# A change to a kernel

A Trainium2 kernel in raw Bass. Each change is traced through the code before it is run; then its result is given, and at the end why.

## The inputs

From the reference program:

~~~python
kernel_name = 'mk_xattn_seq_d4_seqx_r4_88f8f2'
~~~

The reference program's inputs, by name, type and shape:

~~~text
x: float32 [32, 128, 1024]
ctx_4096: float32 [32, 128, 1024]
mask_Bx1x4096_ff1: float32 [32, 1, 1024]
L0_xattn_W_in: float32 [384, 128]
L0_xattn_b_in: float32 [384]
L0_xattn_W_out: float32 [128, 128]
L0_xattn_b_out: float32 [128]
L1_xattn_Wq: float32 [1024, 1024]
L1_xattn_Aq: float32 [1024, 16]
L1_xattn_Bq: float32 [16, 1024]
L1_xattn_Wk: float32 [1024, 256]
L1_xattn_Ak: float32 [1024, 16]
L1_xattn_Bk: float32 [16, 256]
L1_xattn_Wv: float32 [1024, 256]
L1_xattn_Av: float32 [1024, 16]
L1_xattn_Bv: float32 [16, 256]
L1_xattn_Wo: float32 [1024, 1024]
L1_xattn_Ao: float32 [1024, 16]
L1_xattn_Bo: float32 [16, 1024]
L2_xattn_W_in: float32 [384, 128]
L2_xattn_b_in: float32 [384]
L2_xattn_W_out: float32 [128, 128]
L2_xattn_b_out: float32 [128]
L3_xattn_W1: float32 [6, 6]
L3_xattn_g1: float32 [6]
L3_xattn_b1: float32 [6]
L3_xattn_W2: float32 [3, 6]
L3_xattn_g2: float32 [3]
L3_xattn_b2: float32 [3]
L3_xattn_W3: float32 [1, 3]
L3_xattn_g3: float32 [1]
L3_xattn_b3: float32 [1]
~~~

## The kernel

This version passes the check below. Parts that the changes do not touch are left out, as marked.

~~~python
import numpy as np
import concourse.bass as bass
from concourse import mybir
from contextlib import ExitStack
B, C, T = 32, 128, 1024
H0, CHUNK = 8, 64
D0 = C // H0
NH, NKV = 32, 8
HD = T // NH
R = 16
LORA = 32.0 / 16.0
KNN = 30
# ... lines 13 to 28 left out
def program(nc, x_in, ctx_in, mask_in, w_in, b_qkv, w_out, wq, wk, wv, wo, at, bq, bk, bv, bo,
# ... lines 30 to 36 left out
    GR = P
# ... lines 38 to 40 left out
    COLS = PARTS * PCOLS
    CW = 512
    NCH = COLS // CW
    PCH = PCOLS // CW
    stack = ExitStack()
    with stack:
        def sb(name, shape, dt=f32):
            return stack.enter_context(nc.sbuf_tensor(name, shape, dt))
        def sem(name):
            return stack.enter_context(nc.semaphore(name))
# ... lines 51 to 85 left out
        S = [S01[:, n * T:(n + 1) * T] for n in range(2)]
# ... lines 87 to 137 left out
        neg_part = con[96:102, 239:240]
        iota64 = con[:, 243:307]
        xxcol = sb("xxcol", [P, NT])
        mx = [sb(f"mx{n}", [P, 16]) for n in range(2)]
        sm = [sb(f"sm{n}", [P, 16]) for n in range(2)]
        bst = sb("bst", [P, 2, 6])
        mv = sb("mv", [P, 2])
        std = sb("std", [P, 1])
        rstd, drop = sb("rstd", [P, 1]), sb("drop", [P, 1])
        small = sb("small", [P, 20])
        att_mx = mb[:, 0:NB * NT]
        LROWS = [slice(64 * r, 64 * r + R) for r in range(2)]
        loraA = [reg[rows, 0:3072] for rows in LROWS]
        loraO = [kexp[rows, 0:1024] for rows in LROWS]
        loraB = [gat[rows, 0:2560] for rows in LROWS]
        def pb(name, n):
            return stack.enter_context(nc.psum_tensor(name, [P, 512 * n], f32))
        SC = [pb("SCA", 2), pb("SCB", 2)]
        TP = pb("TP", 2)
        PD = pb("PD", 1)
        MISC = pb("MISC", 1)
        w_ld, lora_ps, lora_done, bo_ps, prep_done = (sem(n) for n in (
            "w_ld", "lora_ps", "lora_done", "bo_ps", "prep_done"))
        lora_ld = sem("lora_ld")
        w1_ld = [sem(f"w1_ld{n}") for n in range(4)]
        ctx_ld, x_ld, mask_ld, x3_st, table_st, sph_st = (sem(n) for n in (
            "ctx_ld", "x_ld", "mask_ld", "x3_st", "table_st", "sph_st"))
        idx_read, gather_step, gather_ready, split_ready, split_evac, lo_st, id_st, oh_done, nb_ready, nb_used = (
            sem(n) for n in ("idx_read", "gather_step", "gather_ready", "split_ready", "split_evac", "lo_st", "id_st",
                             "oh_done", "nb_ready", "nb_used"))
        oh_ld = [sem(f"oh_ld{n}") for n in range(NOH)]
        ctxT_ready, xx_ready, pd_ready, q_ready, k_ready, v_ready, v1_ready, hT_ready = (sem(n) for n in (
            "ctxT_ready", "xx_ready", "pd_ready", "q_ready", "k_ready", "v_ready", "v1_ready", "hT_ready"))
        scores_ready, probsT_ready, av_ready, oproj_ready, x3T_ready = (sem(n) for n in (
            "scores_ready", "probsT_ready", "av_ready", "oproj_ready", "x3T_ready"))
        sq_done, xx_evac, ctxT_evac, pd_evac, q_evac, k_evac, v1_evac, hT_evac = (sem(n) for n in (
            "sq_done", "xx_evac", "ctxT_evac", "pd_evac", "q_evac", "k_evac", "v1_evac", "hT_evac"))
        kexp_done, exp_done, et_evac, ot_evac, std_done, tab_done, sqrt_done, atan_done = (sem(n) for n in (
            "kexp_done", "exp_done", "et_evac", "ot_evac", "std_done", "tab_done", "sqrt_done", "atan_done"))
        hm_ready, norm_done, ot_ready = (sem(n) for n in ("hm_ready", "norm_done", "ot_ready"))
        pick_step = sem("pick_step")
        proj_evac, sum_done, blend_step = (sem(n) for n in ("proj_evac", "sum_done", "blend_step"))
        scale_done = sem("scale_done")
        search_step = [sem(f"search_step{n}") for n in range(2)]
        pair_ready, pair_evac, k1_done, res_done, ahead_ld = (sem(n) for n in (
            "pair_ready", "pair_evac", "k1_done", "res_done", "ahead_ld"))
        dve_step, v2_evac, front_done, topk_done, oproj_used, xl_done, var_done = (sem(n) for n in (
            "dve_step", "v2_evac", "front_done", "topk_done", "oproj_used", "xl_done", "var_done"))
        xx_step, xx_parts = sem("xx_step"), sem("xx_parts")
        bias_ready, side_ready = sem("bias_ready"), sem("side_ready")
        own_saved, rel_done, sq_in, atan_in, sph_done, crd_done = (sem(n) for n in (
            "own_saved", "rel_done", "sq_in", "atan_in", "sph_done", "crd_done"))
        rel_step, side_step, turn_step, div_in, div_done = (sem(n) for n in (
            "rel_step", "side_step", "turn_step", "div_in", "div_done"))
# ... lines 192 to 199 stand in the diff
        chunk_ready, wt_done, fin_ready, out_done = (sem(n) for n in (
            "chunk_ready", "wt_done", "fin_ready", "out_done"))
        idl_ld, x3T_ld, x3_ld, out_st = ([sem(f"{w}{n}") for n in range(2)] for w in (
            "idl_ld", "x3T_ld", "x3_ld", "out_st"))
        chan = lambda rows, n, width: arena[0:rows, bass.ds(n * width, width)]
        hstat = reg[:, 0:2 * 6 * NCH].rearrange("p (j n) -> p j n", j=2)
        MK = kexp[:, 0:mlp_k.shape[1]]
        o = 0
        k1 = MK[0:GR, o:o + 5 * 2 * GR].rearrange("p (a n) -> p a n", a=5); o += 5 * 2 * GR
        k2 = MK[0:GR, o:o + 2 * GR].rearrange("p (h n) -> p h n", h=2); o += 2 * GR
        k3 = MK[0:GR, o:o + G]; o += G
        group_mean = MK[0:GR, o:o + GR]; o += GR
        all_mean = MK[0:G, o:o + P]; o += P
        g1, b1, g2, b2, g3, b3 = (MK[:, o + a:o + b] for a, b in ((0, 2), (2, 4), (4, 5), (5, 6), (6, 7), (7, 8)))
        L1w = ET[0:GR, 0:2 * GR]
        act2 = [S[0], S[1], pd[0]]
        att = arena[:, 0:TOTAL]
        att_part = lambda q: att[:, q * GB * PAIRS:(q + 1) * GB * PAIRS]
        def load_part(eng, q):
            for a in range(2):
                eng.dma_start(arena[64 * a:64 * a + HR, q * PCOLS:(q + 1) * PCOLS],
                              sph_dram[q, a, :, :, :, :, :].rearrange("c f g p w -> (c f g) (p w)")).then_inc(part_ld[q], 16)
        LV, HV = 16, 64
        UC = 64
        free = arena[:, B * PAIRS:]
        BD = [free[0:GROWS, n * UC * 64:(n + 1) * UC * 64].rearrange("r (h p j l) -> r h p j l", h=2, p=32, l=LV)
              for n in range(2)]
        WT = [w.rearrange("p (l c j) -> p l c j", l=LV, j=4) for w in (free[:, 8192:12288], reg[:, 0:4096])]
        X3D = [w.rearrange("p (l c) -> p l c", l=LV) for w in (free[:, 12288:14336], kexp[:, :])]
        A1 = [gat[0:GROWS, n * 2048:(n + 1) * 2048].rearrange("r (h p c) -> r h p c", h=2, p=16) for n in range(2)]
        BA = [w[0:GROWS, :].rearrange("r (c l) -> r c l", l=LV) for w in (S01, pd01)]
        ob = [X1[:, :], ET[:, :]]
        x3b = [ctx, X0]
        idl = [ctxT[:, :, :].rearrange("p t c -> p (t c)")[0:GROWS, n * 256:(n + 1) * 256] for n in range(2)]
        Ltmp = ctxT[:, :, :].rearrange("p t c -> p (t c)")[0:GROWS, 512:768]
        Lf = [maskT[0:GROWS, n * 256:(n + 1) * 256] for n in range(2)]
        Hf = [maskT[0:GROWS, 512 + n * 256:768 + n * 256] for n in range(2)]
        attn = [OT[:, n * PAIRS:(n + 1) * PAIRS].rearrange("p (t k) -> p t k", t=NT) for n in range(2)]
        attT = [TP[0:GROWS, n * 512:n * 512 + 256] for n in range(2)]
        FIN = [PD, MISC]
        hmv = small[:, 0:4].rearrange("p (j s) -> p j s", j=2)
        stat, mean, tstd, dev = (small[:, o:o + 2] for o in (4, 6, 8, 10))
        gain, shift = small[:, 12:16], small[:, 16:20]
        def roots(act, i):
            act.wait_ge(sq_in, i + 1)
            nc.scalar.activation(roots_of, roots_of, ACT.Sqrt)
            nc.scalar.activation(hyp, hyp, ACT.Sqrt)
            nc.scalar.activation(rel_x, rel_x, ACT.Abs).then_inc(sqrt_done, 1)
        def angles(act, i):
            act.wait_ge(atan_in, i + 1)
            nc.scalar.activation(sph[:, 1:3, :], sph[:, 1:3, :], ACT.Arctan).then_inc(atan_done, 1)
        BLK = stack.enter_context(nc.Block())
        waited = sem("waited")
        def settle(eng):
            eng.sem_inc(waited, 1)
# ... lines 255 to 261 left out
        def _(sp):
# ... lines 263 to 302 left out
            with sp.Fori(0, NB // 2) as pair:
# ... lines 304 to 319 left out
            for q in range(PARTS):
                sp.wait_ge(l3_seen, (q + 1) * PCH // 2)
# ... lines 322 to 344 left out
            with sp.Fori(0, NB // 2 - 1) as pair:
# ... lines 346 to 356 left out
        def _(pool):
# ... lines 358 to 366 left out
            pool.sem_inc(idx_read, 1)
# ... lines 368 to 397 left out
            def sides(i, part=None):
# ... lines 399 to 421 left out
                if part in (None, 3):
# ... lines 423 to 425 left out
                    pool.sem_inc(sq_in, 1)
            def tangents(i, part=None):
# ... lines 428 to 443 left out
                if part in (None, 1):
# ... lines 445 to 449 left out
                    pool.sem_inc(atan_in, 1)
# ... lines 451 to 480 left out
            pool.sem_inc(sph_done, 1)
# ... lines 482 to 554 left out
            with pool.Fori(0, NB // 2) as pair:
# ... lines 556 to 564 left out
            pool.sem_inc(lh_done, 2)
# ... lines 566 to 581 left out
            with pool.Fori(0, NB // 2) as pair:
# ... lines 583 to 585 left out
        def _(pe):
            mm = nc.tensor.matmul
            pe.wait_ge(lora_ld, 16 * 12)
            for n, (W, kc, w) in enumerate(WCHUNKS):
                if n >= 2:
                    pe.wait_ge(lora_done, n - 1)
                for c in range(0, w, 512):
                    r = c // 512 if w > 512 else n % 2
                    last = mm(SC[n % 2][:, c:min(c + 512, w)], A_OF[r][id(W)][:, kc * P:(kc + 1) * P],
# ... lines 595 to 651 left out
            pe.sem_inc(nb_ready, NOH)
            pe.sem_inc(scores_ready, 1)
            pe.sem_inc(av_ready, 2)
            def rounds(i):
                def keys(s):
# ... lines 657 to 660 left out
                    for h in range(2):
                        last = mm(SC[1][:, h * 512:(h + 1) * 512], WL[s][:, 128:256], ctx[:, h * 512:(h + 1) * 512],
                                  start=True, stop=True)
                    last.then_inc(k_ready, 1)
                def queries(s):
# ... lines 666 to 669 left out
                    for h in range(2):
                        last = mm(SC[0][:, h * 512:(h + 1) * 512], WL[s][:, 0:128], ctx[:, h * 512:(h + 1) * 512],
                                  start=True, stop=True)
                    last.then_inc(q_ready, 1)
                def chunk_values(s):
                    pe.wait_ge(*((proj_evac, i * 2 + 1) if s else (oproj_used, i + 1)))
                    own = WL[s][:, 256:384].rearrange("p (q e d) -> p q e d", e=2, d=D0)
                    for n in range(T // CHUNK):
                        for h in range(2):
                            last = mm(TP[64 * h:64 * h + 64, n * 64:(n + 1) * 64],
                                      ctx[:, n * CHUNK:(n + 1) * CHUNK], own[:, :, h, :], start=True, stop=True)
                    last.then_inc(v_ready, 1)
                def turn_context():
                    pe.wait_ge(v2_evac, i * 2 + 1)
                    for t in range(NT):
                        last = nc.tensor.transpose(TP[:, t * P:(t + 1) * P], ctx[:, t * P:(t + 1) * P], ident)
                    last.then_inc(ctxT_ready, 1)
                def turn_hidden():
                    pe.wait_ge(v2_evac, i * 2 + 2)
                    pe.wait_ge(xl_done, i * 2 + 2)
                    for kc in range(KC):
                        last = nc.tensor.transpose(TP[:, kc * P:(kc + 1) * P], X1[:, kc * P:(kc + 1) * P], ident)
                    last.then_inc(hT_ready, 1)
                def full_keys():
                    pe.wait_ge(ctxT_evac, i + 1)
                    pe.wait_ge(et_evac, i * 24 + 12)
                    for c in range(2):
                        for kc in range(KC):
                            last = mm(SC[1][:, c * P:(c + 1) * P], Wk[:, kc, c * P:(c + 1) * P], ctxT[:, kc, :],
                                      start=(kc == 0), stop=(kc == KC - 1))
                    last.then_inc(k_ready, 1)
                def full_values():
                    pe.wait_ge(ctxT_evac, i + 1)
                    pe.wait_ge(et_evac, i * 24 + 12)
                    for kc in range(KC):
                        last = mm(SC[1][:, 512:768], ctxT[:, kc, :], Wv[:, kc, :], start=(kc == 0), stop=(kc == KC - 1))
# ... lines 706 to 714 left out
                def scores(s, g):
                    pe.wait_ge(et_evac, i * 24 + 8 * s + 2 * g + 2)
                    if s == 2:
# ... lines 718 to 720 left out
                        for b in range(2):
                            c = 2 * g + b
                            for half in range(2):
                                rows, o = slice(64 * half, 64 * half + 64), half * 512 + b * 256
                                last = mm(SC[g % 2][:, o:o + 256], q1[rows, c * P:(c + 1) * P],
# ... lines 726 to 736 left out
                    bias = mbias[:, g * 128:(g + 1) * 128].rearrange("p (b k) -> p b k", b=2)
                    for half in range(2):
                        mm(SC[g % 2][:, half * 512:(half + 1) * 512], side[:, :],
                           bias.unsqueeze(2).broadcast_to([6, 2, 4, CHUNK]), start=True, stop=False)
                    wide = kexp[:, (g % 2) * T:(g % 2 + 1) * T].rearrange("p (h t) -> p h t", h=4)
                    for j in range(4):
                        for half in range(2):
                            k = j ^ half
                            c, o, rows = 4 * g + k, half * 512 + (j // 2) * 256, slice(64 * half, 64 * half + 64)
                            last = mm(SC[g % 2][64 * (k % 2):64 * (k % 2) + 64, o:o + 256],
# ... lines 747 to 750 left out
                def turn_probs(s, h):
                    pe.wait_ge(exp_done, i * 24 + 8 * s + h + 1)
                    for j in range(4):
                        o = h % 2 * 512 + j * P
                        last = nc.tensor.transpose(SC[h // 2 % 2][:, o:o + P], S[h // 2 % 2][:, o:o + P], ident)
                    last.then_inc(probsT_ready, 1)
                def weigh(s, h):
# ... lines 758 to 770 left out
                    for b in range(2):
                        if s == 2:
                            c = 2 * g + b
                            for j in (2 * bank, 2 * bank + 1):
                                o = bank * 512 + b * 256 + j % 2 * P
                                d = base + (4 * b + j) * (HD + 1)
                                last = mm(TP[:, d:d + HD + 1], ET[:, o:o + P],
                                          V1[:, c // 4 * 4 + j, :], start=True, stop=True)
                            continue
                        for pair in (2 * bank, 2 * bank + 1):
                            for half in range(2):
                                o = bank * 512 + b * 256 + pair % 2 * P + 64 * half
                                d = base + (4 * b + pair) * 2 * VW
                                last = mm(TP[64 * half:64 * half + 64, d:d + 2 * VW],
# ... lines 785 to 788 left out
                def outputs(n):
                    pe.wait_ge(norm_done, i * 12 + n + 1)
                    for b in range(2):
                        o = n % 2 * 512 + b * P
                        last = nc.tensor.transpose(TP[:, o:o + P], on[n % 2][:, b * P:(b + 1) * P], ident)
                    last.then_inc(ot_ready, 1)
                def project(s):
                    pe.wait_ge(ot_evac, i * 12 + 4 * s + 4)
                    for h in range(2):
                        last = mm(TP[:, h * 512:(h + 1) * 512], WL[s][:, 384:512], OT[:, h * 512:(h + 1) * 512],
                                  start=True, stop=True)
                    last.then_inc(oproj_ready, 1)
                def project_full(h):
                    pe.wait_ge(ot_evac, i * 12 + 12)
                    pe.wait_ge(et_evac, i * 24 + 26)
                    for c in range(KC):
                        last = mm(SC[0][:, h * 512:(h + 1) * 512], OT[:, c * P:(c + 1) * P],
# ... lines 806 to 903 left out
                turn_probs(2, 2)
                turn_probs(2, 3)
                weigh(2, 0)
                weigh(2, 1)
                weigh(2, 2)
                turn_probs(2, 4)
                weigh(2, 3)
                scores(2, 3)
                outputs(8)
                outputs(9)
                distance(i, 7, 1, (pd_evac, i * 16 + 15))
                fill(i, 10, MISC)
                turn_probs(2, 5)
                turn_probs(2, 6)
                norms(i + 1, 0, (pd_evac, i * 16 + 16))
                turn_probs(2, 7)
                weigh(2, 4)
                weigh(2, 5)
                weigh(2, 6)
                weigh(2, 7)
                norms(i + 1, 1, (xx_evac, i * 3 + 4))
                fill(i, 11, MISC)
                outputs(10)
                outputs(11)
                norms(i + 1, 2, (xx_evac, i * 3 + 5))
                project_full(0)
                project_full(1)
                distance(i + 1, 0, 0, (xx_evac, i * 3 + 6))
                distance(i + 1, 0, 1, (pd_evac, i * 16 + 17))
            with pe.Fori(0, NB // 2) as pair:
                for u in range(2):
                    rounds(pair * 2 + u)
            pe.wait_ge(pd_evac, NB * 16 + 2)
            x3_half(NB, 0)
            x3_half(NB, 1, (tab_done, NB * 2 + 1))
            split(NB)
            pe.wait_ge(split_evac, NB + 1)
            pe.wait_ge(tab_done, NB * 2 + 2)
            def first_layer(n, u):
                for h in range(2):
                    for a in range(2):
                        rows, o = slice(64 * a, 64 * a + HR), 64 * a
                        last = mm(SC[u][o:o + 64, h * CW:(h + 1) * CW], L1w[rows, h * GR + 64 * a:h * GR + 64 * a + 64],
                                  arena[rows, n * CW:(n + 1) * CW], start=True, stop=True)
                last.then_inc(l1_ready, 1)
            pe.wait_ge(coef_done, 1)
            pe.wait_ge(part_ld[0], 32)
            for n in range(PCH):
                if n >= AHEAD:
                    fill(NB, n - AHEAD, (MISC, PD)[(n - AHEAD) % 2], 1)
                pe.wait_ge(l1_seen, n + 1)
                first_layer(n, n % 2)
            for n in range(PCH - AHEAD, GROUPS):
                fill(NB, n, (MISC, PD)[n % 2], 1)
# ... lines 958 to 963 stand in the diff
                        last = mm(TP[64 * a:64 * a + 64, u * CW:(u + 1) * CW], k2[rows, h, 64 * a:64 * a + 64],
                                  S[u][rows, h * CW:(h + 1) * CW], start=(h == 0), stop=(h == 1))
                last.then_inc(l2_ready, 1)
            def norm_sums(l):
                for n in range(2):
                    pe.wait_ge(stat_in, 2 * l + n + 1)
                    if l < 2:
                        w = 2 - l
                        mm(PD[0:GR, 0:w], group_mean, stat[0:GR, 0:w], start=True, stop=True).then_inc(stat_ps, 1)
                    else:
                        mm(PD[:, 0:1], all_mean, stat[0:G, 0:1], start=True, stop=True).then_inc(stat_ps, 1)
            pe.sem_inc(l2_ready, 2)
            pe.sem_inc(l3_ready, 3)
            for q in range(1, PARTS):
                pe.wait_ge(part_ld[q], 32)
                for n in range(q * PCH, (q + 1) * PCH):
                    pe.wait_ge(l1_seen, n + 1)
                    first_layer(n, n % 2)
            norm_sums(0)
            pe.wait_ge(coef_done, 2)
            first_layer(0, 0)
            for n in range(NCH - 1):
                pe.wait_ge(h1_lin, n + 2)
                first_layer(n + 1, (n + 1) % 2)
                second_layer(n, n % 2)
            second_layer(NCH - 1, 1)
            norm_sums(1)
            with pe.Fori(0, PARTS) as i:
                for u in range(PCH // 2):
                    n = i * (PCH // 2) + u
                    pe.wait_ge(a2_done, n + 1)
                    pe.wait_ge(h3_done, n + 1)
                    for h in range(2):
                        last = mm(SC[u % 2][0:G, h * CW:(h + 1) * CW], k3, act2[u % 3][0:GR, h * CW:(h + 1) * CW],
                                  start=True, stop=True)
                    last.then_inc(l3_ready, 1)
            norm_sums(2)
            def transposes(i, par):
                pe.wait_ge(attn_done, i + 1)
                pe.wait_ge(ba_done, i * 2 + 2)
                for half in range(2):
                    last = nc.tensor.transpose(attT[par][:, half * P:(half + 1) * P],
                                               attn[par][:, 4 * half:4 * half + 4, :].rearrange("p t k -> p (t k)"), ident)
                last.then_inc(attT_ready, 1)
            def chunk(i, c):
                v = c // 2
                pe.wait_ge(a_done, i * 8 + c + 17)
                if c % 2 == 0:
                    pe.wait_ge(bd_done, i * 4 + v + 5)
                pe.wait_ge(wt_done, i * 8 + c + 1)
                settle(pe)
                for p in range(16):
                    for h in range(2):
                        last = mm(SC[c % 2][64 * h:64 * h + 64, p * 64:(p + 1) * 64], A1[c % 2][:, h, p, :],
# ... lines 1018 to 1059 left out
            pe.sem_inc(attT_ready, 2)
            pe.sem_inc(chunk_ready, 4)
            pe.sem_inc(fin_ready, 4)
# ... lines 1063 to 1065 left out
            with pe.Fori(0, (NB - 4) // 4) as four:
# ... lines 1067 to 1071 left out
        def _(act):
            A = nc.scalar.activation
            act.wait_ge(w_ld, N_WLD)
            for n in range(2):
                A(bqs[:, n:n + 1], bL[:, n, 0:1], ACT.Copy, scale=0.25)
            act.dma_start(ctx[:, :], ctx_in[0, :, :]).then_inc(ctx_ld, 16)
            def norms(b, part, reused=True):
# ... lines 1079 to 1081 left out
                if part < 2:
                    A(xxrow[0:96, part * 512:(part + 1) * 512], PD[0:96, :], ACT.Copy, scale=-0.5).then_inc(xx_evac, 1)
                else:
                    A(xxcol[:, :], PD[:, 0:NT], ACT.Copy).then_inc(xx_evac, 1)
                    act.wait_ge(xx_evac, b * 3 + 3)
            def distance(b, t, h, reused=True):
# ... lines 1088 to 1090 left out
                A(pd[t % 2][:, h * 512:(h + 1) * 512], PD[:, :], ACT.Identity,
                  bias=xxcol[:, t:t + 1], scale=2.0).then_inc(pd_evac, 1)
            def split_evacuate(i):
                act.wait_ge(split_ready, i + 1)
                A(loT[:, :], MISC[0:GROWS, 0:256], ACT.Copy)
                A(idT[:, :], MISC[0:GROWS, 256:512], ACT.Copy).then_inc(split_evac, 1)
            act.wait_ge(ctx_ld, 16)
            A(X0[:, :], ctx[:, :], ACT.Square).then_inc(sq_done, 1)
# ... lines 1099 to 1102 left out
            def x3_half(i, h):
                act.wait_ge(x3T_ready, i * 2 + h + 1)
                A(hT_flat[:, h * 512:(h + 1) * 512], PD[:, :], ACT.Copy).then_inc(tab_done, 1)
            act.sem_inc(et_evac, 4)
            def rounds(i):
                def key_evacuate(s):
# ... lines 1109 to 1111 left out
                    A(kT, SC[1][:, :], ACT.Identity, bias=bL[:, s, 1:2]).then_inc(k_evac, 1)
                    act.wait_ge(k_evac, i * 3 + 2 * s + 1)
                def query_evacuate(s):
# ... lines 1115 to 1117 left out
                    A(q_sb, SC[0][:, :], ACT.Identity, bias=bqs[:, s:s + 1], scale=0.25).then_inc(q_evac, 1)
                def value_evacuate(s):
                    act.wait_ge(v_ready, i * 2 + s + 1)
                    for h in range(2):
                        rows = slice(64 * h, 64 * h + 64)
                        last = A(V2[rows, :, h, 0:D0], TP[rows, :].rearrange("p (c d) -> p c d", d=D0), ACT.Copy)
                    last.then_inc(v2_evac, 1)
                def expand(s, g):
                    act.wait_ge(scores_ready, i * 24 + 1 + max(0, 8 * s + 2 * g - 2))
                    for h in range(4):
                        o = (g % 2) * T + h * 256
                        last = A(kexp[:, o:o + 256], kT[:, g * 256:(g + 1) * 256], ACT.Copy, scale=headmask[:, h:h + 1])
                    last.then_inc(kexp_done, 1)
                def context_evacuate():
# ... lines 1132 to 1134 left out
                    A(ctxT[:, :, :].rearrange("p t c -> p (t c)"), TP[:, :], ACT.Copy).then_inc(ctxT_evac, 1)
                def hidden_evacuate():
                    act.wait_ge(table_st, i * 16 + 16)
                    act.wait_ge(hT_ready, i + 1)
                    A(hT_flat, TP[:, :], ACT.Copy).then_inc(hT_evac, 1)
                def full_key_evacuate():
                    act.wait_ge(k_ready, i * 3 + 2)
                    A(k1_plain, SC[1][:, 0:256], ACT.Copy).then_inc(k_evac, 1)
                    act.wait_ge(k_evac, i * 3 + 2)
                def full_value_evacuate():
                    act.wait_ge(v1_ready, i + 1)
                    A(V1[:, :, 0:HD], SC[1][:, 512:768].rearrange("p (h d) -> p h d", d=HD), ACT.Copy).then_inc(v1_evac, 1)
                def expand_full():
                    act.wait_ge(scores_ready, i * 24 + 15)
                    halves = kexp[:, 0:512].rearrange("p (c j t) -> p c j t", c=2, j=2)
                    for j in range(2):
                        last = A(halves[:, :, j, :], k1_plain.rearrange("p (c t) -> p c t", c=2), ACT.Copy,
                                 scale=pairmask[:, j:j + 1])
                    last.then_inc(k1_done, 1)
                def pair_evacuate(pair):
                    act.wait_ge(pair_ready, i * 4 + pair + 1)
                    A(q1[:, pair * 256:(pair + 1) * 256], PD[:, 0:256], ACT.Copy,
                      scale=float(HD) ** -0.5).then_inc(pair_evac, 1)
                def exponentials(s, h):
                    keys, g, half = (P if s == 2 else CHUNK), h // 2 % 2, h % 2
                    act.wait_ge(front_done, i * 12 + 4 * s + h // 2 + 1)
                    for r in range(half * 512 // keys, (half + 1) * 512 // keys):
                        last = A(S[g][:, r * keys:(r + 1) * keys], SC[g][:, r * keys:(r + 1) * keys],
                                 ACT.Exp, bias=mx[g][:, r:r + 1])
                    last.then_inc(exp_done, 1)
                def evict(s, h):
# ... lines 1166 to 1168 left out
                    A(ET[:, o:o + 512], SC[h // 2 % 2][:, o:o + 512], ACT.Copy).then_inc(et_evac, 1)
                def output(n):
                    act.wait_ge(ot_ready, i * 12 + n + 1)
                    A(OT[:, n % 4 * 256:(n % 4 + 1) * 256], TP[:, n % 2 * 512:n % 2 * 512 + 256],
                      ACT.Copy).then_inc(ot_evac, 1)
                def pick(n):
                    act.wait_ge(nb_ready, i * GROUPS + n + NOH + 1)
                    act.wait_ge(crd_done, i * GROUPS + n + 1)
                    A(prod[:, :, :, :].rearrange("p k t c -> p (k t c)"), MISC[:, 0:6 * OHROWS * NT],
                      ACT.Copy).then_inc(nb_used, 1)
                def square():
                    act.wait_ge(ahead_ld, i * 16 + 16)
                    act.wait_ge(res_done, i + 2)
                    A(X0[:, :], hT_flat, ACT.Square).then_inc(sq_done, 1)
                def deviation(n):
                    act.wait_ge(var_done, i * 2 + n + 1)
                    A(std[:, :], mv[:, 1:2], ACT.Sqrt, bias=eps).then_inc(std_done, 1)
                def apply(n, y):
                    act.wait_ge(scale_done, i * 2 + n + 1)
                    A(y[:, :], y[:, :], ACT.Identity, bias=drop[:, :], scale=rstd[:, :]).then_inc(xl_done, 1)
                def project_evacuate(s, y):
                    act.wait_ge(oproj_ready, i * 3 + s + 1)
                    A(y[:, :], TP[:, :], ACT.Identity, bias=bof[:, s:s + 1]).then_inc(proj_evac, 1)
# ... lines 1192 to 1296 left out
                exponentials(1, 7)
                exponentials(2, 0)
                exponentials(2, 1)
                distance(i, 6, 0)
                evict(1, 6)
                pick(8)
                evict(1, 7)
                evict(2, 0)
                evict(2, 1)
                output(6)
                output(7)
                distance(i, 6, 1)
                exponentials(2, 2)
                project_evacuate(1, X0)
                exponentials(2, 3)
                exponentials(2, 4)
                exponentials(2, 5)
                evict(2, 2)
                evict(2, 3)
                evict(2, 4)
                pick(9)
                distance(i, 7, 0)
                output(8)
                square()
                distance(i, 7, 1)
                exponentials(2, 6)
                exponentials(2, 7)
                output(9)
                evict(2, 5)
                pick(10)
                evict(2, 6)
                load_context()
                evict(2, 7)
                norms(i + 1, 0)
                norms(i + 1, 1)
                angles(act, i)
                output(10)
                output(11)
                pick(11)
                norms(i + 1, 2)
                distance(i + 1, 0, 0)
                deviation(1)
                distance(i + 1, 0, 1)
                apply(1, X0)
            with act.Fori(0, NB // 2) as pair:
                for u in range(2):
                    rounds(pair * 2 + u)
            act.wait_ge(xl_done, NB * 2 + 1)
            act.dma_start(x3_dram[NB - 1, :, :], X0[:, :]).then_inc(x3_st, 16)
            for h in range(2):
                x3_half(NB, h)
            act.wait_ge(tab_done, NB * 2 + 2)
            act.dma_start(table_dram[NB - 1, :, :].rearrange("(t p) r -> p t r", p=P), tab).then_inc(table_st, 16)
            split_evacuate(NB)
            for b in (NB, NB + 1):
# ... lines 1352 to 1357 stand in the diff
                w = 2 if l == 0 else 1
# ... lines 1359 to 1373 stand in the diff
                settle(act)
                A(act2[u % 3][0:GR, :], chan(GR, n, 2 * CW), ACT.Identity,
                  scale=gain[0:GR, 2:3], bias=shift[0:GR, 2:3]).then_inc(a2_lin, 1)
            def logits(n, u):
                act.wait_ge(l3_ready, n + 4)
                settle(act)
                A(chan(G, n, 2 * CW), SC[u % 2][0:G, :], ACT.Copy).then_inc(h3_done, 1)
            def third_part(first, last):
                for u in range(PCH // 2):
                    if not last or u + 2 < PCH // 2:
                        second_norm(first + u + 2, u + 2)
                    logits(first + u, u)
            for n in range(2):
                second_norm(n, n)
            if PARTS > 1:
                with act.Fori(0, PARTS - 1) as i:
                    third_part(i * (PCH // 2), False)
            third_part((PARTS - 1) * (PCH // 2), True)
            norm_root(2, P)
            act.wait_ge(att_ld, 16 * PIECES * PARTS)
            for q in range(PARTS):
                A(att_part(q), att_part(q), ACT.Identity, scale=gain[:, 3:4], bias=shift[:, 3:4]).then_inc(att_lin, 1)
            def exponentials(q):
                act.wait_ge(att_in, q + 1)
                A(att_part(q), att_part(q), ACT.Exp).then_inc(att_exp, 1)
            for q in range(PARTS):
                exponentials(q)
            def blocks(i, v, part):
                half, w = v // 2, v % 2
                if part == 0:
                    act.wait_ge(ba_done, i * 2 + half + 5)
                    act.wait_ge(chunk_ready, i * 8 + 2 * v + 2)
                src = BA[half].rearrange("r (h p) l -> r h p l", h=2)[:, :, 32 * w:32 * w + 32, :]
                for j in (2 * part, 2 * part + 1):
                    last = A(BD[v % 2][:, :, :, j, :], src, ACT.Copy, scale=blockmask[0:GROWS, j:j + 1])
                if part:
                    last.then_inc(bd_done, 1)
            def columns(i, c):
                half = c // 4
                act.wait_ge(chunk_ready, i * 8 + c + 5)
                if c % 4 == 0:
                    act.wait_ge(fin_ready, i * 2 + half + 3)
                A(WT[half][:, :, c % 4 * 16:c % 4 * 16 + 16, :].rearrange("p l c j -> p l (c j)"),
                  SC[c % 2][:, :].rearrange("p (n l) -> p l n", l=LV), ACT.Copy).then_inc(wt_done, 1)
            def aggregate(i, last=False):
                for v in (1, 2):
                    blocks(i, v, 0)
                    blocks(i, v, 1)
                    columns(i, 2 * v - 2)
                    columns(i, 2 * v - 1)
                blocks(i, 3, 0)
                columns(i, 4)
                blocks(i, 3, 1)
                columns(i, 5)
                if not last:
# ... lines 1429 to 1432 left out
            act.sem_inc(bd_done, 4)
            act.sem_inc(wt_done, 2)
            blocks(0, 0, 0)
            blocks(0, 0, 1)
            with act.Fori(0, NB // 4 - 1) as four:
# ... lines 1438 to 1443 left out
        def _(dve):
            V = nc.vector
            dve.sem_inc(nb_used, 1)
            dve.sem_inc(topk_done, 1)
            dve.sem_inc(oproj_used, 1)
            dve.sem_inc(xl_done, 1)
            dve.sem_inc(bias_ready, 1)
            dve.sem_inc(res_done, 1)
            V.memset(V1[:, :, HD:HD + 1], 1.0)
            for n, (W, kc, w) in enumerate(WCHUNKS):
# ... lines 1454 to 1456 left out
                V.scalar_tensor_tensor(W[:, kc, :], SC[n % 2][:, 0:w], LORA, W[:, kc, :],
# ... lines 1458 to 1491 left out
            def rounds(i):
# ... lines 1493 to 1523 left out
                def front(s, g):
# ... lines 1525 to 1527 left out
                    V.reduce_max(mx[g % 2][:, 0:rows], SC[g % 2][:, :].rearrange("p (r k) -> p r k", k=keys), AX.X,
                                 negate=True).then_inc(front_done, 1)
                def normalise(n):
# ... lines 1531 to 1535 left out
                    got = TP[:, n % 2 * 512:n % 2 * 512 + rows * (width + 1)].rearrange("p (r d) -> p r d", d=width + 1)
# ... lines 1537 to 1540 left out
                def full_residual():
# ... lines 1542 to 1544 left out
                    step(V.tensor_tensor(X0[:, :], SC[0][:, :], X1[:, :], ALU.add))
                    dve.sem_inc(oproj_used, 1)
                def moments(y):
                    if y is X1:
                        dve.wait_ge(sum_done, i + 1)
                    for h in range(2):
                        last = V.bn_stats(bst[:, h, :], y[:, h * 512:(h + 1) * 512])
# ... lines 1552 to 1595 left out
                divide(i)
                search(3, 7, 8)
                onehot(i, 7)
                onehot(i, 8)
                search(4, 0, 2)
                search(3, 8, 9)
                search(4, 2, 3)
                front(1, 2)
                search(4, 3, 6)
                normalise(4)
                search(4, 6, 7)
                search(3, 9, 11)
                search(4, 7, 9)
                front(1, 3)
                normalise(5)
                onehot(i, 9)
                search(4, 9, 11)
                onehot(i, 10)
                front(2, 0)
                search(5, 0, 4)
                normalise(6)
                normalise(7)
                search(5, 4, 6)
                onehot(i, 11)
                front(2, 1)
                front(2, 2)
                search(5, 6, 9)
                search(6, 0, 1)
                search(5, 9, 10)
                normalise(8)
                search(5, 10, 11)
                normalise(9)
                front(2, 3)
                search(6, 1, 4)
                search(7, 0, 3)
                normalise(10)
                normalise(11)
                search(7, 3, 5)
                search(6, 4, 6)
                search(7, 5, 9)
                search(6, 6, 7)
                search(7, 9, 10)
                search(6, 7, 11)
                search(7, 10, 11)
                full_residual()
                moments(X0)
                scaled(1)
                assert chain[0] == DVE_STEPS, chain[0]
            with dve.Fori(0, NB // 2) as pair:
                for u in range(2):
                    rounds(pair * 2 + u)
            tail = [0]
            def step_tail(ins):
                tail[0] += 1
                ins.then_inc(dve_step, 1)
# ... lines 1651 to 1657 stand in the diff
            step(V.tensor_tensor(k1[:, 2, :], k1[:, 2, :], k1[:, 4, :], ALU.add))
            step(V.scalar_tensor_tensor(L1w, k1[:, 2, :], -1.0 / 3.0, L1w, ALU.mult, ALU.add))
            dve.sem_inc(coef_done, 1)
            def stats(n, u):
                dve.wait_ge(l1_ready, n + 1)
                settle(dve)
                for h in range(2):
                    last = V.bn_stats(hstat[0:GR, h, bass.ds(n * 6, 6)], SC[u][0:GR, h * CW:(h + 1) * CW])
                last.then_inc(l1_seen, 1)
            def first_stats(lo, hi):
                with dve.Fori(lo, hi) as i:
                    for u in range(2):
                        stats(i * 2 + u, u)
            for n in range(AHEAD):
                stats(n, n % 2)
            onehot(NB, 0)
            for n in range(GROUPS):
                if n + 1 < GROUPS:
                    onehot(NB, n + 1)
                consume(NB, n, (MISC, PD)[n % 2])
                if n == 6:
                    divide(NB)
                if n + AHEAD < PCH:
                    stats(n + AHEAD, n % 2)
            for q in range(1, PARTS):
                first_stats(q * PCH // 2, (q + 1) * PCH // 2)
                if q == 1:
                    divide(NB + 1)
            def batch_norm(l, rows, out_rows, g, b):
                w, o = ((2, 0), (1, 2), (1, 3))[l]
                settle(dve)
                for j in range(w):
                    last = V.bn_aggr(hmv[0:rows, j, :], hstat[0:rows, j, :])
                step(last)
                step(V.tensor_copy(stat[0:rows, 0:w], hmv[0:rows, 0:w, 0]))
                dve.sem_inc(stat_in, 1)
                dve.wait_ge(stat_ps, 2 * l + 1)
                step(V.tensor_copy(mean[0:out_rows, 0:w], PD[0:out_rows, 0:w]))
                step(V.tensor_tensor(dev[0:rows, 0:w], hmv[0:rows, 0:w, 0], mean[0:rows, 0:w], ALU.subtract))
                step(V.tensor_tensor(dev[0:rows, 0:w], dev[0:rows, 0:w], dev[0:rows, 0:w], ALU.mult))
                step(V.tensor_tensor(stat[0:rows, 0:w], dev[0:rows, 0:w], hmv[0:rows, 0:w, 1], ALU.add))
                dve.sem_inc(stat_in, 1)
                dve.wait_ge(tstd_done, l + 1)
                gain_l, shift_l = gain[0:out_rows, o:o + w], shift[0:out_rows, o:o + w]
                step(V.reciprocal(gain_l, tstd[0:out_rows, 0:w]))
                step(V.tensor_tensor(gain_l, gain_l, g[0:out_rows, :], ALU.mult))
                step(V.tensor_tensor(dev[0:out_rows, 0:w], gain_l, mean[0:out_rows, 0:w], ALU.mult))
                step(V.tensor_tensor(shift_l, b[0:out_rows, :], dev[0:out_rows, 0:w], ALU.subtract))
                dve.sem_inc(coef_done, 1)
            dve.wait_ge(l1_seen, NCH + 2)
            batch_norm(0, GR, GR, g1, b1)
            def leaky(buf, n, lin, done):
                s = buf[0:GR, :]
                dve.wait_ge(lin, n)
                V.scalar_tensor_tensor(s, s, 0.2, s, ALU.mult, ALU.max).then_inc(done, 1)
# ... lines 1713 to 1720 stand in the diff
                    leaky(S[1 - u], i * 2 + u + 4, h1_lin, h1_done)
                    second_stats(i * 2 + u, u)
# ... lines 1723 to 1729 stand in the diff
                settle(dve)
                for h in range(2):
                    last = V.bn_stats(hstat[0:G, 0, bass.ds(n * 12 + h * 6, 6)], chan(G, n * 2 + h, CW))
                last.then_inc(l3_seen, 1)
            def third_part(first, last):
                for u in range(PCH // 2):
                    if not last or u + 2 < PCH // 2:
                        leaky(act2[(u + 2) % 3], first + u + 3, a2_lin, a2_done)
                    third_stats(first + u)
            for n in range(2):
                leaky(act2[n], n + 1, a2_lin, a2_done)
            if PARTS > 1:
                with dve.Fori(0, PARTS - 1) as i:
                    third_part(i * (PCH // 2), False)
            third_part((PARTS - 1) * (PCH // 2), True)
            dve.wait_ge(l3_seen, NCH // 2)
            batch_norm(2, G, P, g3, b3)
            rows = GB * NT
            parts = [(att_part(q).rearrange("p (r k) -> p r k", k=KNN), att_mx[:, q * rows:(q + 1) * rows])
                     for q in range(PARTS)]
            def shifted(q):
                a, m = parts[q]
                dve.wait_ge(att_lin, q + 1)
                step(V.scalar_tensor_tensor(a, a, 0.2, a, ALU.mult, ALU.max))
                step(V.reduce_max(m, a, AX.X))
                V.tensor_tensor(a, a, m.unsqueeze(2).broadcast_to([P, rows, KNN]), ALU.subtract).then_inc(att_in, 1)
            for q in range(PARTS):
                shifted(q)
            for q in range(PARTS):
                a, m = parts[q]
                dve.wait_ge(att_exp, q + 1)
                step(V.reduce_sum(m, a, AX.X))
                step(V.reciprocal(m, m))
            def normalise(i, par):
                dve.wait_ge(attT_ready, i + 1)
                settle(dve)
                V.tensor_tensor(attn[par], att[:, bass.ds(i * PAIRS, PAIRS)].rearrange("p (t k) -> p t k", k=KNN),
                                att_mx[:, bass.ds(i * NT, NT)].unsqueeze(2).broadcast_to([P, NT, KNN]),
                                ALU.mult).then_inc(attn_done, 1)
            def weights(i, par, half):
                if half == 0:
                    dve.wait_ge(lh_done, i + 3)
                    dve.wait_ge(attT_ready, i + 3)
                dve.wait_ge(bd_done, i * 4 + 2 * half + 2)
                settle(dve)
                cols = slice(half * P, (half + 1) * P)
                for l in range(LV):
                    last = V.scalar_tensor_tensor(BA[half][:, :, l], Lf[par][:, cols], float(l), attT[par][:, cols],
                                                  ALU.is_equal, ALU.mult)
                last.then_inc(ba_done, 1)
            def onehots(i, par, c):
                half, part = c // 4, c % 4
                dve.wait_ge(chunk_ready, i * 8 + c + 3)
                settle(dve)
# ... lines 1784 to 1815 left out
            dve.sem_inc(a_done, 16)
            dve.sem_inc(ba_done, 4)
            dve.sem_inc(out_done, 2)
            for n in range(2):
                dve.sem_inc(out_st[n], 16)
# ... lines 1821 to 1824 left out
            with dve.Fori(0, (NB - 4) // 4) as four:
# ... lines 1826 to 1882 left out
def layout(d):
# ... lines 1884 to 1886 left out
    bias = np.stack([np.concatenate([g(f"L{l}_xattn_b_in").reshape(3, C), g(f"L{l}_xattn_b_out").reshape(1, C)])
                     for l in (0, 2)])
    return {
        "x": t(g("x")), "ctx": t(g("ctx_4096")), "mask": t(g("mask_Bx1x4096_ff1")),
        "w_in": t(np.stack([g(f"L{l}_xattn_W_in").T for l in (0, 2)])),
        "b_qkv": t(bias.transpose(2, 0, 1)),
# ... lines 1893 to 1910 left out
~~~

## The check

Each version is built for the chip and then run in the instruction-level simulator with its race detector on. The run must end, and the outputs must be finite and agree with the reference within bounds. A version can fail by a data race, a semaphore race, a deadlock, NaN or inf, wrong values, a read of memory that it has not written, or a refusal by the build. The simulator fills memory that was never written with NaN and refuses most reads of bytes that still belong to an earlier tile. The race detector takes semaphore waits and drains, with what follows from them, as order. Queue order serves between TensorE's matmuls and transposes, except in the row-tile case below; on another engine it does not order a compute instruction's write after an earlier compute instruction's read, whatever the distance. It also counts as data races, when nothing orders them, two engines on one PSUM bank and 32-partition quadrant, reads included; two matmuls from different row tiles of one tiling mode into one bank and quadrant; and two Pool instructions in which different Q7 cores both read or both write the same 16 partitions, the cores being counted from each operand's start partition. A wait on an engine's compute instruction covers its earlier compute instructions. Most reads of SBUF or PSUM bytes last written under another tensor's name are refused, padding included.

## Change 1, to the kernel above

~~~diff
--- before.py
+++ after.py
@@ -192,8 +192,8 @@
         part_ld = [sem(f"part_ld{q}") for q in range(PARTS)]
         mlp_ld, stat_in, stat_ps, tstd_done, coef_done, h3_st, att_ld, att_lin, att_in, att_exp = (sem(n) for n in (
             "mlp_ld", "stat_in", "stat_ps", "tstd_done", "coef_done", "h3_st", "att_ld", "att_lin", "att_in", "att_exp"))
-        l1_ready, l1_seen, h1_lin, h1_done, l2_ready, h2_done, a2_lin, a2_done, l3_ready, l3_seen, h3_done = (
-            sem(n) for n in ("l1_ready", "l1_seen", "h1_lin", "h1_done", "l2_ready", "h2_done", "a2_lin", "a2_done",
+        l1_ready, l1_seen, h1_lin, h1_done, l2_ready, h2_done, h2_seen, a2_lin, a2_done, l3_ready, l3_seen, h3_done = (
+            sem(n) for n in ("l1_ready", "l1_seen", "h1_lin", "h1_done", "l2_ready", "h2_done", "h2_seen", "a2_lin", "a2_done",
                              "l3_ready", "l3_seen", "h3_done"))
         lh_step, lh_done, attn_done, attT_ready, ba_done, bd_done, a_done = (sem(n) for n in (
             "lh_step", "lh_done", "attn_done", "attT_ready", "ba_done", "bd_done", "a_done"))
@@ -958,6 +958,7 @@
             def second_layer(n, u):
                 pe.wait_ge(h1_done, n + 1)
                 pe.wait_ge(h2_done, n + 1)
+                pe.wait_ge(h2_seen, n + 1)
                 for h in range(2):
                     for a in range(2):
                         rows = slice(64 * a, 64 * a + HR)
@@ -1352,6 +1353,7 @@
                 roots(act, b)
                 angles(act, b)
             act.sem_inc(h1_lin, 2)
+            act.sem_inc(h2_done, 2)
             act.sem_inc(h3_done, 2)
             def norm_root(l, rows):
                 act.wait_ge(stat_ps, 2 * l + 2)
@@ -1359,15 +1361,27 @@
                 A(tstd[0:rows, 0:w], PD[0:rows, 0:w], ACT.Sqrt, bias=eps[0:rows, :]).then_inc(tstd_done, 1)
                 act.wait_ge(coef_done, l + 2)
             norm_root(0, GR)
-            with act.Fori(0, NCH // 2) as i:
+            def first_norm(n, u):
+                act.wait_ge(l1_ready, n + NCH + 1)
+                act.wait_ge(l2_ready, n + 1)
+                settle(act)
+                for h in range(2):
+                    last = A(S[u][0:GR, h * CW:(h + 1) * CW], SC[u][0:GR, h * CW:(h + 1) * CW], ACT.Identity,
+                             scale=gain[0:GR, h:h + 1], bias=shift[0:GR, h:h + 1])
+                last.then_inc(h1_lin, 1)
+            def second_keep(n, u):
+                act.wait_ge(l2_ready, n + 3)
+                settle(act)
+                A(chan(GR, n, CW), TP[0:GR, u * CW:(u + 1) * CW], ACT.Copy).then_inc(h2_done, 1)
+            first_norm(0, 0)
+            first_norm(1, 1)
+            with act.Fori(0, NCH // 2 - 1) as i:
                 for u in range(2):
-                    n = i * 2 + u
-                    act.wait_ge(l1_ready, n + NCH + 1)
-                    act.wait_ge(l2_ready, n + 1)
-                    for h in range(2):
-                        last = A(S[u][0:GR, h * CW:(h + 1) * CW], SC[u][0:GR, h * CW:(h + 1) * CW], ACT.Identity,
-                                 scale=gain[0:GR, h:h + 1], bias=shift[0:GR, h:h + 1])
-                    last.then_inc(h1_lin, 1)
+                    second_keep(i * 2 + u, u)
+                    first_norm(i * 2 + 2 + u, u)
+            second_keep(NCH - 2, 0)
+            second_keep(NCH - 1, 1)
+            act.wait_ge(h2_done, NCH + 2)
             norm_root(1, GR)
             def second_norm(n, u):
                 act.wait_ge(l3_ready, n + 1)
@@ -1651,7 +1665,7 @@
                 dve.wait_ge(dve_step, NB * DVE_STEPS + tail[0])
             step = step_tail
             dve.sem_inc(l1_seen, 2)
-            dve.sem_inc(h2_done, 2)
+            dve.sem_inc(h2_seen, 2)
             dve.wait_ge(mlp_ld, 16)
             V.tensor_tensor(L1w, k1[:, 0, :], k1[:, 1, :], ALU.add)
             step(V.tensor_tensor(k1[:, 2, :], k1[:, 2, :], k1[:, 3, :], ALU.add))
@@ -1713,8 +1727,7 @@
             def second_stats(n, u):
                 dve.wait_ge(l2_ready, n + 3)
                 settle(dve)
-                V.bn_stats(hstat[0:GR, 0, bass.ds(n * 6, 6)], TP[0:GR, u * CW:(u + 1) * CW])
-                V.tensor_copy(chan(GR, n, CW), TP[0:GR, u * CW:(u + 1) * CW]).then_inc(h2_done, 1)
+                V.bn_stats(hstat[0:GR, 0, bass.ds(n * 6, 6)], TP[0:GR, u * CW:(u + 1) * CW]).then_inc(h2_seen, 1)
             leaky(S[0], 3, h1_lin, h1_done)
             with dve.Fori(0, NCH // 2 - 1) as i:
                 for u in range(2):
@@ -1723,7 +1736,7 @@
             leaky(S[1], NCH + 2, h1_lin, h1_done)
             second_stats(NCH - 2, 0)
             second_stats(NCH - 1, 1)
-            dve.wait_ge(h2_done, NCH + 2)
+            dve.wait_ge(h2_seen, NCH + 2)
             batch_norm(1, GR, GR, g2, b2)
             def third_stats(n):
                 dve.wait_ge(h3_done, n + 3)
~~~

### Trace

1. Hunks in order.
- Semaphores: `h2_seen` is added beside `h2_done`.
- PE `second_layer`: gains `pe.wait_ge(h2_seen, n + 1)` before its matmuls into `TP[64 * a:64 * a + 64, u * CW:(u + 1) * CW]`.
- ACT preamble: `act.sem_inc(h2_done, 2)`.
- ACT loop: becomes `first_norm(n, u)` (reads SC[u], writes S[u], increments `h1_lin`) and `second_keep(n, u)` (reads TP half u, writes `chan(GR, n, CW)`, increments `h2_done`), then `act.wait_ge(h2_done, NCH + 2)`.
- DVE preamble: `sem_inc(h2_seen, 2)` replaces the one on `h2_done`.
- DVE `second_stats`: keeps `bn_stats` on TP half u, now incrementing `h2_seen`, and loses its `tensor_copy`.
- DVE end wait: moves to `h2_seen`.

2. Do the counts run without deadlock? The preambles give `h1_lin`=2, `h2_done`=2, `h2_seen`=2 and `l2_ready`=2. `first_norm(0)` waits `l1_ready` NCH+1, met by PE's `first_layer(0, 0)`, and `l2_ready` 1; `h1_lin` becomes 3. PE at n=0 waits `h1_lin` 2, issues `first_layer(1)`, then `second_layer(0)` waits `h1_done` 1, which DVE's `leaky(S[0], 3, h1_lin, h1_done)` gives. Its other waits, `h2_done` 1 and `h2_seen` 1, are already met. `l2_ready` becomes 3.
ACT's `first_norm(1)` needs `l2_ready` 2 and raises `h1_lin` to 4. `second_keep(0)` needs `l2_ready` 3 and raises `h2_done` to 3, and `first_norm(2)` needs 3.

3. A middle trip, n=2: `second_layer(2)` needs `h2_done` 3 and `h2_seen` 3, given by `second_keep(0)` and `second_stats(0)`, the two readers of the same TP half. It also needs `h1_done` 3, from `leaky` on `first_norm(2)`'s output. PE's earlier `first_layer(3)` waits `h1_lin` 4, which `first_norm(1)` gives. No cycle appears.
Last trip: `first_norm(NCH - 1)` is the last call in the loop. `second_keep(NCH - 1, 1)` waits `l2_ready` NCH+2, reached by `second_layer(NCH - 1, 1)`. Totals are `h2_done` = `h2_seen` = NCH+2, matching both end waits. The chain ends.

4. Is overwriting the arena chunk safe? `second_keep(n)` writes columns n*CW to (n+1)*CW, which `first_layer(n)` read. It waits on `l2_ready` n+3, incremented by `second_layer(n)`, issued after `first_layer(n)` and `first_layer(n+1)` on PE. The Trainium skill's tensor engine page states that matmuls start and complete in program order, so that read is over. The later chunk `first_layer(n+2)` reads other columns.

5. S[u] and SC[u]: `first_norm(n + 2)` overwrites the S half that `second_layer(n)` read, and its `l2_ready` n+3 wait covers that read. `leaky` of chunk n finished earlier, through PE's `h1_done` n+1 wait. SC[u] is rewritten by `first_layer(n + 2)` after `h1_lin` n+3, which is `first_norm(n)`. This closes.

6. Later reads of `chan`: `second_norm` on ACT reads what ACT wrote, and `act.wait_ge(h2_done, NCH + 2)` stands between. `hstat` is written by `bn_stats` and read by `bn_aggr` after `dve.wait_ge(h2_seen, NCH + 2)`. Both close.

7. Operand legality: a Copy activation from PSUM to SBUF of [GR, 512] is ordinary for ScalarE. TP is one tensor of two banks, CW=512 fp32 = 2048 bytes, so half u is exactly one bank. No refusal is seen.

8. Who touches the TP bank at the same time? In the old code both reads of TP half u were on DVE. Now ACT has `act.wait_ge(l2_ready, n + 3)` then `A(chan(GR, n, CW), TP[0:GR, u * CW:(u + 1) * CW], ...)`, while DVE has `dve.wait_ge(l2_ready, n + 3)` then `V.bn_stats(..., TP[0:GR, u * CW:(u + 1) * CW])`. For n=0 both wait for 3 and both read bank 0 of TP on the same partitions and quadrants. Does another wait order them?

9. DVE before ACT: ACT would have to wait on `h2_seen`, or on something after `second_stats(0)`. `second_keep(0)` waits only on `l2_ready` 3. That comes from `second_layer(0)`, whose `h2_seen` wait of 1 is met by the preamble. Nothing there covers `second_stats(0)`.

10. ACT before DVE: DVE would need `h2_done` 3, or a later ACT increment. Before `second_stats(0)` DVE runs `leaky(S[1], 4, h1_lin, h1_done)`. `h1_lin` 4 comes from `first_norm(1)`, issued before `second_keep(0)`. In general DVE waits `h1_lin` n+4, the increment of `first_norm(n + 1)`, and `second_keep(n)` follows that one on ACT. At the tail, `leaky(S[1], NCH + 2, ...)` rests on `first_norm(NCH - 1)`, again before both final keeps. Neither direction is ordered, for any n.

11. Does read against read matter? The check counts two engines on one bank and quadrant, reads included. The Trainium skill's PSUM page says ScalarE reading with VectorE reading one bank and quadrant raises `PSUM_COLLISION` and mostly returns wrong data. The new PE waits only protect the bank from the following write, not the readers from each other.

12. Semaphore race? `h2_done` is incremented by ACT only, `h2_seen` by DVE only, each in one stream. None found.

13. Weighing: counts, buffers and operands hold. The one fault is the unordered pair of ACT and DVE reads on TP's bank, present from n=0 and at every n, with both engines released by the same increment. The forecast is a data race in the form of a PSUM bank conflict, met before any other failure.

Verdict before the run: it fails with a data race (chance of passing: 3 in 100).

### Result

The version failed with a data race.

~~~text
PsumBankConflict: PSUM bank conflict (core 0): DVE READ(TP) and the earlier Activation READ(TP) both use PSUM bank 4, partitions 0-31, and nothing orders them: the earlier instruction is Activation instruction #9533 and engine DVE is only synchronized with Activation instructions through #9532.
Prior Instruction I-11498 : ACT Activation out=[dt.float32@arena_set:R[Activation_tmp_11496][[25088, 128], [1, 512]]] in=[dt.float32@TP_set:[[1024, 128], [1, 512]], 0, 1, 0] func=ActivationFunctionType.Copy  update:S[h2_done]++1
Current Instruction I-13790 : DVE BNStats out=[dt.float32@reg_set:R[DVE_tmp_13795][[5512, 128], [1, 6]]] in=[dt.float32@TP_set:[[1024, 128], [1, 512]]]  update:S[h2_seen]++1
~~~

## Trying a fix

Steps 8 to 10 found this. I-11498, Activation #9533, is the Copy of `second_keep`; I-13790 is the BNStats of `second_stats`. Both read TP in bank 4, and DVE is synchronized only through #9532. `second_keep` must wait for the matching `h2_seen`, n + 3.

~~~diff
--- before.py
+++ after.py
@@ -1372,4 +1372,5 @@
             def second_keep(n, u):
                 act.wait_ge(l2_ready, n + 3)
+                act.wait_ge(h2_seen, n + 3)
                 settle(act)
                 A(chan(GR, n, CW), TP[0:GR, u * CW:(u + 1) * CW], ACT.Copy).then_inc(h2_done, 1)
~~~

The two preamble counts make `h2_seen` n + 3 the end of `second_stats(n)`, so the Copy follows that read. The next statistics on the bank follow `second_layer(n + 2)`, which waits for this Copy through `h2_done` n + 3. The new risk is a cycle, but `second_stats(n)` needs only `first_norm(n + 1)`, which ACT issues before `second_keep(n)`, also at the tail. A fault hidden behind the first remains possible. Chance of passing: 93 in 100.

The patched version passed the check.

The pass confirms that ordering the two readers clears the conflict and that the added wait closes no cycle; the patched version was not run on a chip. It cures the fault and gives up the overlap of the two reads of one TP half. "must wait" is too strong: `second_stats` could wait for `h2_done` n + 3. "needs only `first_norm(n + 1)`" omits `second_layer(n)`. The `h2_seen` wait in `second_layer` is now implied by `h2_done` from n = 2 on; at n = 0 and 1 both counts come from the preambles, and the `h1_done` wait already follows DVE's.

## Why change 1 failed

The check counts reads against reads when two engines use one PSUM bank and quadrant, and the Trainium skill's PSUM page gives the same rule. Before change 1 both reads stood on DVE, so no second engine read the bank there. The page measures `PSUM_COLLISION` and mostly wrong data on trn2, so a chip is exposed whenever the reads overlap; that was not run here.

The trace in hindsight. Steps 8 to 10 decided it: the same wait value 3 at n = 0, then a search for order in both directions. Their reading holds, and the result settles the read-against-read question of step 11 for the checker. The failing version was not run to the end, so the freedom from deadlock argued in steps 2 and 3 was open there; the patched version, which adds one wait to the same chain, ran to the end.

To carry over. When one of two reads of a PSUM tile moves to another engine, look for a wait that orders the two readers of the same bank and quadrant; a shared wait on the producer, and waits that only hold back the next write, do not order them.
